# Completion semaphores of the cross-attention context loads in a hand-synchronised decoder-layer kernel

A Trainium2 kernel in raw Bass, reviewed for correctness before it was run.

## The reference

~~~python
import numpy as np
import jax
import jax.numpy as jnp
def _softmax(x, axis=-1):
    return jax.nn.softmax(x, axis=axis)
def _gelu(x):
    return jax.nn.gelu(x, approximate=True)
def _silu(x):
    return jax.nn.silu(x)
def _sigmoid(x):
    return jax.nn.sigmoid(x)
def _layernorm(x, axis=-1, eps=1e-05):
    m = jnp.mean(x, axis=axis, keepdims=True)
    v = jnp.var(x, axis=axis, keepdims=True)
    return (x - m) / jnp.sqrt(v + eps)
def _scatter_add(tgt, idx, src, axis=0):
    return tgt.at[idx].add(src)
def _segment_sum(src, seg, n):
    return jax.ops.segment_sum(src, seg, n)
kernel_name = 'mk_decoder_preln_d1_seqx_r8_2d7449'
def setup_inputs(seed: int=0):
    np.random.seed(seed)
    _w = jnp.asarray
    def _rec_inputs():
        import jax
        import jax.numpy as jnp
        _rk = jax.random.key(seed)
        x = -0.000125 + 0.9999 * jax.random.normal(jax.random.fold_in(_rk, 1), (2, 256, 512), jnp.float32)
        _lenS = 256 - jax.random.randint(jax.random.fold_in(_rk, 7), (2,), 0, max(1, 256 // 4) + 1, jnp.int32)
        _lenS2 = 512 - jax.random.randint(jax.random.fold_in(_rk, 8), (2,), 0, max(1, 512 // 4) + 1, jnp.int32)
        _ctx_4096P = jax.random.normal(jax.random.fold_in(_rk, 11), (2, 16, 512), jnp.float32)
        _ctx_4096c = jax.random.dirichlet(jax.random.fold_in(_rk, 511), 0.3 * jnp.ones((16,), jnp.float32), (2, 512))
        _ctx_4096t = jnp.einsum('bsk,bkd->bsd', _ctx_4096c, _ctx_4096P)
        _ctx_4096t = _ctx_4096t * jax.lax.rsqrt(jnp.mean(jnp.square(_ctx_4096t)) + 1e-12) * 0.953939
        ctx_4096 = -5.72187e-05 + 0.999849 * (_ctx_4096t + 0.3 * jax.random.normal(jax.random.fold_in(_rk, 611), (2, 512, 512), jnp.float32))
        return (x, ctx_4096)
    x, ctx_4096 = _rec_inputs()
    def _L0_attn_setup():
        import jax, jax.numpy as jnp
        import numpy as np
        H_M, P_M, G_M, N_M, K_CONV, CHUNK = (128, 64, 8, 128, 4, 128)
        D_MODEL = 512
        D_INNER = H_M * P_M
        CONV_DIM = D_INNER + 2 * G_M * N_M
        PROJ_DIM = D_INNER + CONV_DIM + H_M
        EPS = 1e-05
        def segsum(x):
            l = x.shape[-1]
            xe = jnp.broadcast_to(x[..., None], x.shape + (l,))
            m1 = jnp.tril(jnp.ones((l, l), dtype=bool), -1)
            s = jnp.cumsum(jnp.where(m1, xe, 0.0), axis=-2)
            m2 = jnp.tril(jnp.ones((l, l), dtype=bool), 0)
            return jnp.where(m2, s, -jnp.inf)
        def causal_conv(x, w, bconv):
            k = w.shape[1]
            s = x.shape[1]
            xp = jnp.pad(x, ((0, 0), (k - 1, 0), (0, 0)))
            y = sum((xp[:, i:i + s, :] * w[:, i] for i in range(k)))
            return y + bconv
        key = jax.random.key(seed)
        ks = jax.random.split(key, 8)
        B_, S = (1, 256)
        sc = 0.02
        return {'x': jax.random.normal(ks[0], (B_, S, D_MODEL), dtype=jnp.float32), 'norm_w': jnp.ones((D_MODEL,), dtype=jnp.float32), 'in_proj_w': jax.random.normal(ks[1], (PROJ_DIM, D_MODEL), dtype=jnp.float32) * sc, 'conv_w': jax.random.normal(ks[2], (CONV_DIM, K_CONV), dtype=jnp.float32) * 0.2, 'conv_b': jnp.zeros((CONV_DIM,), dtype=jnp.float32), 'dt_bias': jax.random.uniform(ks[3], (H_M,), dtype=jnp.float32) * 0.1, 'A_log': jnp.log(1.0 + 15.0 * jax.random.uniform(ks[4], (H_M,), dtype=jnp.float32)), 'Dp': jnp.ones((H_M,), dtype=jnp.float32), 'gnorm_w': jnp.ones((D_INNER,), dtype=jnp.float32), 'out_proj_w': jax.random.normal(ks[5], (D_MODEL, D_INNER), dtype=jnp.float32) * sc}
    _L0_attn_all = _L0_attn_setup()
    _L0_attn_in = {k: v for k, v in _L0_attn_all.items() if k in ('norm_w', 'in_proj_w', 'conv_w', 'conv_b', 'dt_bias', 'A_log', 'Dp', 'gnorm_w', 'out_proj_w')}
    del _L0_attn_all
    def _L0_xattn_setup():
        import jax, jax.numpy as jnp
        import numpy as np
        QMIN = 0.0
        QMAX = 255.0
        def fake_quant(x, scale, zp):
            s = scale.reshape(())
            z = zp.reshape(())
            q = jnp.clip(jnp.round(x / s + z), QMIN, QMAX)
            return (q - z) * s
        key = jax.random.key(seed)
        k1, k2 = jax.random.split(key)
        B, M, K, N = (4, 256, 512, 512)
        x1 = jax.random.normal(k1, (B, M, K), dtype=jnp.float32)
        x2 = jax.random.normal(k2, (B, K, N), dtype=jnp.float32)
        x1_scale = jnp.full((1,), 8.0 / 255.0, dtype=jnp.float32)
        x1_zp = jnp.full((1,), 128.0, dtype=jnp.float32)
        x2_scale = jnp.full((1,), 8.0 / 255.0, dtype=jnp.float32)
        x2_zp = jnp.full((1,), 128.0, dtype=jnp.float32)
        return {'x1': x1, 'x2': x2, 'x1_scale': x1_scale, 'x1_zp': x1_zp, 'x2_scale': x2_scale, 'x2_zp': x2_zp}
    _L0_xattn_all = _L0_xattn_setup()
    _L0_xattn_in = {k: v for k, v in _L0_xattn_all.items() if k in ('x1_scale', 'x1_zp', 'x2_scale', 'x2_zp')}
    del _L0_xattn_all
    def _L0_ffn_setup():
        import jax, jax.numpy as jnp
        import numpy as np
        NUM_EXPERTS = 4
        HIDDEN = 512
        RANK = 8
        ALPHA = 8.0
        SCALE = ALPHA / RANK
        key = jax.random.key(seed)
        ks = jax.random.split(key, 6)
        B, T, H, E, R = (4, 512, HIDDEN, NUM_EXPERTS, RANK)
        x = jax.random.normal(ks[0], (B, T, H), dtype=jnp.float32)
        W_up = jax.random.normal(ks[1], (H, H), dtype=jnp.float32) / np.sqrt(H)
        gate_w = jax.random.normal(ks[2], (E, H), dtype=jnp.float32) / np.sqrt(H)
        expert_bias = jnp.zeros((E,), dtype=jnp.float32)
        lora_A = jax.random.normal(ks[3], (E, R, H), dtype=jnp.float32) / np.sqrt(H)
        lora_B = jax.random.normal(ks[4], (E, H, R), dtype=jnp.float32) * 0.01
        return {'x': x, 'W_up': W_up, 'gate_w': gate_w, 'expert_bias': expert_bias, 'lora_A': lora_A, 'lora_B': lora_B}
    _L0_ffn_all = _L0_ffn_setup()
    _L0_ffn_in = {k: v for k, v in _L0_ffn_all.items() if k in ('W_up', 'gate_w', 'expert_bias', 'lora_A', 'lora_B')}
    del _L0_ffn_all
    return {'x': x, 'ctx_4096': ctx_4096, 'L0_attn_norm_w': _L0_attn_in['norm_w'], 'L0_attn_in_proj_w': _L0_attn_in['in_proj_w'], 'L0_attn_conv_w': _L0_attn_in['conv_w'], 'L0_attn_conv_b': _L0_attn_in['conv_b'], 'L0_attn_dt_bias': _L0_attn_in['dt_bias'], 'L0_attn_A_log': _L0_attn_in['A_log'], 'L0_attn_Dp': _L0_attn_in['Dp'], 'L0_attn_gnorm_w': _L0_attn_in['gnorm_w'], 'L0_attn_out_proj_w': _L0_attn_in['out_proj_w'], 'L0_xattn_x1_scale': _L0_xattn_in['x1_scale'], 'L0_xattn_x1_zp': _L0_xattn_in['x1_zp'], 'L0_xattn_x2_scale': _L0_xattn_in['x2_scale'], 'L0_xattn_x2_zp': _L0_xattn_in['x2_zp'], 'L0_ffn_W_up': _L0_ffn_in['W_up'], 'L0_ffn_gate_w': _L0_ffn_in['gate_w'], 'L0_ffn_expert_bias': _L0_ffn_in['expert_bias'], 'L0_ffn_lora_A': _L0_ffn_in['lora_A'], 'L0_ffn_lora_B': _L0_ffn_in['lora_B']}
def reference(x, ctx_4096, L0_attn_norm_w, L0_attn_in_proj_w, L0_attn_conv_w, L0_attn_conv_b, L0_attn_dt_bias, L0_attn_A_log, L0_attn_Dp, L0_attn_gnorm_w, L0_attn_out_proj_w, L0_xattn_x1_scale, L0_xattn_x1_zp, L0_xattn_x2_scale, L0_xattn_x2_zp, L0_ffn_W_up, L0_ffn_gate_w, L0_ffn_expert_bias, L0_ffn_lora_A, L0_ffn_lora_B):
    import jax
    import jax.numpy as jnp
    def _L0_attn_ref(x, norm_w, in_proj_w, conv_w, conv_b, dt_bias, A_log, Dp, gnorm_w, out_proj_w):
        import jax, jax.numpy as jnp
        import numpy as np
        H_M, P_M, G_M, N_M, K_CONV, CHUNK = (128, 64, 8, 128, 4, 128)
        D_MODEL = 512
        D_INNER = H_M * P_M
        CONV_DIM = D_INNER + 2 * G_M * N_M
        PROJ_DIM = D_INNER + CONV_DIM + H_M
        EPS = 1e-05
        def segsum(x):
            l = x.shape[-1]
            xe = jnp.broadcast_to(x[..., None], x.shape + (l,))
            m1 = jnp.tril(jnp.ones((l, l), dtype=bool), -1)
            s = jnp.cumsum(jnp.where(m1, xe, 0.0), axis=-2)
            m2 = jnp.tril(jnp.ones((l, l), dtype=bool), 0)
            return jnp.where(m2, s, -jnp.inf)
        def causal_conv(x, w, bconv):
            k = w.shape[1]
            s = x.shape[1]
            xp = jnp.pad(x, ((0, 0), (k - 1, 0), (0, 0)))
            y = sum((xp[:, i:i + s, :] * w[:, i] for i in range(k)))
            return y + bconv
        b, s, _ = x.shape
        residual = x
        h = x * jax.lax.rsqrt(jnp.mean(x * x, axis=-1, keepdims=True) + EPS) * norm_w
        proj = jnp.einsum('bsd,od->bso', h, in_proj_w)
        gate = proj[..., :D_INNER]
        hBC = proj[..., D_INNER:D_INNER + CONV_DIM]
        dt = proj[..., D_INNER + CONV_DIM:]
        hBC = jax.nn.silu(causal_conv(hBC, conv_w, conv_b))
        hid = hBC[..., :D_INNER].reshape(b, s, H_M, P_M)
        B = hBC[..., D_INNER:D_INNER + G_M * N_M].reshape(b, s, G_M, N_M)
        C = hBC[..., D_INNER + G_M * N_M:].reshape(b, s, G_M, N_M)
        dt = jax.nn.softplus(dt + dt_bias)
        A = -jnp.exp(A_log)
        pad = -s % CHUNK
        D_res = Dp[None, None, :, None] * hid
        hid_dt = hid * dt[..., None]
        A_full = A[None, None, :] * dt
        def padseq(t):
            return jnp.pad(t, [(0, 0), (0, pad)] + [(0, 0)] * (t.ndim - 2))
        hid_dt, A_full, Bp, Cp = (padseq(hid_dt), padseq(A_full), padseq(B), padseq(C))
        S = s + pad
        c, l = (S // CHUNK, CHUNK)
        hc = hid_dt.reshape(b, c, l, H_M, P_M)
        Ac = A_full.reshape(b, c, l, H_M).transpose(0, 3, 1, 2)
        rep = H_M // G_M
        Bh = jnp.repeat(Bp.reshape(b, c, l, G_M, N_M), rep, axis=3)
        Ch = jnp.repeat(Cp.reshape(b, c, l, G_M, N_M), rep, axis=3)
        A_cs = jnp.cumsum(Ac, axis=-1)
        L = jnp.exp(segsum(Ac))
        M = jnp.einsum('bcihn,bcjhn->bcijh', Ch, Bh) * jnp.transpose(L, (0, 2, 3, 4, 1))
        Y_diag = jnp.einsum('bcijh,bcjhp->bcihp', M, hc)
        decay_states = jnp.exp(A_cs[..., -1:] - A_cs)
        states = jnp.einsum('bclhn,bhcl,bclhp->bchpn', Bh, decay_states, hc)
        A_last = jnp.pad(A_cs[..., -1], ((0, 0), (0, 0), (1, 0)))
        decay_chunk = jnp.exp(segsum(A_last))
        states_cat = jnp.concatenate([jnp.zeros_like(states[:, :1]), states], axis=1)
        prev_states = jnp.einsum('bhij,bjhpn->bihpn', decay_chunk, states_cat)[:, :-1]
        Y_off = jnp.einsum('bclhn,bchpn,bhcl->bclhp', Ch, prev_states, jnp.exp(A_cs))
        y = (Y_diag + Y_off).reshape(b, S, H_M, P_M)[:, :s] + D_res
        y = y.reshape(b, s, D_INNER)
        yg = y * jax.nn.silu(gate)
        gsz = D_INNER // G_M
        ygr = yg.reshape(b, s, G_M, gsz)
        ygr = ygr * jax.lax.rsqrt(jnp.mean(ygr * ygr, axis=-1, keepdims=True) + EPS)
        y = ygr.reshape(b, s, D_INNER) * gnorm_w
        out = jnp.einsum('bsd,od->bso', y, out_proj_w)
        return residual + out
    def _L0_xattn_ref(x1, x2, x1_scale, x1_zp, x2_scale, x2_zp):
        import jax, jax.numpy as jnp
        import numpy as np
        QMIN = 0.0
        QMAX = 255.0
        def fake_quant(x, scale, zp):
            s = scale.reshape(())
            z = zp.reshape(())
            q = jnp.clip(jnp.round(x / s + z), QMIN, QMAX)
            return (q - z) * s
        q1 = fake_quant(x1, x1_scale, x1_zp)
        q2 = fake_quant(x2, x2_scale, x2_zp)
        return jnp.matmul(q1, q2)
    def _L0_ffn_ref(x, W_up, gate_w, expert_bias, lora_A, lora_B):
        import jax, jax.numpy as jnp
        import numpy as np
        NUM_EXPERTS = 4
        HIDDEN = 512
        RANK = 8
        ALPHA = 8.0
        SCALE = ALPHA / RANK
        B, T, H = x.shape
        E = gate_w.shape[0]
        x_flat = x.reshape(-1, H)
        logits = x_flat @ gate_w.T + expert_bias
        top1 = jnp.argmax(logits, axis=-1)
        one_hot = jax.nn.one_hot(top1, E, dtype=x_flat.dtype)
        base_out = jnp.einsum('bth,oh->bto', x, W_up)
        z = jnp.einsum('nh,erh->ner', x_flat, lora_A)
        d = jnp.einsum('ner,ehr->neh', z, lora_B) * SCALE
        delta = jnp.einsum('neh,ne->nh', d, one_hot)
        return base_out + delta.reshape(B, T, H)
    x = x + _L0_attn_ref(_layernorm(x, axis=-1), L0_attn_norm_w, L0_attn_in_proj_w, L0_attn_conv_w, L0_attn_conv_b, L0_attn_dt_bias, L0_attn_A_log, L0_attn_Dp, L0_attn_gnorm_w, L0_attn_out_proj_w)
    x = x + _L0_xattn_ref(_layernorm(x, axis=-1), ctx_4096, L0_xattn_x1_scale, L0_xattn_x1_zp, L0_xattn_x2_scale, L0_xattn_x2_zp)
    x = x + _L0_ffn_ref(_layernorm(x, axis=-1), L0_ffn_W_up, L0_ffn_gate_w, L0_ffn_expert_bias, L0_ffn_lora_A, L0_ffn_lora_B)
    return x
_drawn_inputs = setup_inputs
def setup_inputs(seed=0):
    import zlib
    import numpy as np
    out = dict(_drawn_inputs(seed))
    spreads = {'L0_attn_norm_w': (1.0, 0.2),
     'L0_attn_conv_b': (0.0, 0.1),
     'L0_attn_Dp': (1.0, 0.2),
     'L0_attn_gnorm_w': (1.0, 0.2),
     'L0_ffn_expert_bias': (0.0, 0.8)}
    factors = {'L0_attn_dt_bias': 8.0,
     'L0_attn_A_log': 4.63,
     'L0_ffn_gate_w': 8.0,
     'L0_ffn_lora_A': 8.0,
     'L0_ffn_lora_B': 8.0}
    for name, (base, spread) in spreads.items():
        noise = np.random.default_rng([zlib.crc32(name.encode()), seed]).standard_normal(out[name].shape)
        drawn = base * np.exp(spread * noise) if base else spread * noise
        out[name] = jnp.asarray(drawn.astype(out[name].dtype))
    for name, factor in factors.items():
        out[name] = (out[name] * factor).astype(out[name].dtype)
    return out
~~~

## The kernel before

This version failed with a semaphore race:

~~~text
SemaphoreRace: DVE (I-4274) waits for semaphore $113 ctx_in_s >= 16, which can be met by SP (I-582) (incremented it to 16) and also by SP (I-583) (incremented it to 32): on hardware the wait may pass after either.
~~~

Parts that the change does not touch are left out, as marked.

~~~python
from contextlib import ExitStack
import numpy as np
import concourse.bass as bass
from concourse import mybir
P = 128
D_MODEL = 512
KT = D_MODEL // P
TOK = 512
BLK = TOK // P
SEQS, SEQ = 2, 256
GROUPS = 8
PAIRS = 8
HEADS = 16
HD = 64
TILES = 2 * PAIRS + 2
CONVS = PAIRS + 2
WRING = 3
LEAD = 2
RING = 4
HALF = PAIRS // 2
TAPS = 4
PAD_TILES = 4
ROW = 32
EPS = 1e-5
MASKED = -1e30
EXPERTS, RANK = 4, 8
LORA = EXPERTS * RANK
ROUND = float(2 ** 23)
MID = 128.0
# ... lines 30 to 32 left out
ACT = mybir.ActivationFunctionType
ALU = mybir.AluOpType
AX_X = mybir.AxisListType.X
CREDIT = 2
O_CREDIT = 2 * BLK
A_CREDIT = BLK
def decoder_program(nc, x, w_in, conv_tab, d_tab, gn_tab, nw_tab, dtb_tab, alog_tab, w_out, ctx_in,
                    w_up, w_z, lora_b, consts, acs_rows, out):
    x_blocks = x.rearrange("b (c p) d -> p (b c) d", p=P)
    out_blocks = out.rearrange("b (c p) d -> p (b c) d", p=P)
    ctx_tiles = ctx_in.rearrange("b (k p) n -> p b k n", p=P)
    with ExitStack() as stack:
        def sem(name):
            return stack.enter_context(nc.semaphore(name))
# ... lines 47 to 83 left out
        var_e = put("var_e", [P, BLK], F32)
        rstd_t = put("rstd_t", [P, BLK], F32)
        hid = put("hid", [P, RING, TOK], F32)
        gate = put("gate", [P, RING, TOK], F32)
        b_t = put("b_t", [P, TOK], F32)
        c_t = put("c_t", [P, TOK], F32)
        c_cur = put("c_cur", [P, SEQS, P], F32)
        b_tok = put("b_tok", [P, SEQS, P], F32)
        cb = put("cb", [P, BLK, P], F32)
        rows = put("rows", [ROW + 2, TOK], F32R)
        decay = put("decay", [P, 2, 2, TOK], F32)
        eacs = put("eacs", [P, 2, 2, SEQS, P], F32)
        c_dec = put("c_dec", [P, 2, 2, SEQS, P], F32)
        hc = put("hc", [P, 2, BLK, P], F32)
        hcd = put("hcd", [P, 2, SEQS, P], F32)
        prev = put("prev", [P, 2, SEQS, P], F32)
        y1 = put("y1", [P, TOK], F32)
        yg = put("yg", [P, 2, TOK], F32)
        ysq = put("ysq", [P, 2, TOK], F32)
        ysum = put("ysum", [P, TOK], F32)
        o_part = put("o_part", [P, BLK, D_MODEL], F32)
        cacc = put("cacc", [P, 2, SEQS, SEQ], F32)
        th = put("th", [P, 2, TOK], F32)
        thg = put("thg", [P, TOK], F32)
        wo_raw = put("wo_raw", [P, 2, D_MODEL], F32)
        h_hi = put("h_hi", [P, KT, TOK], F32R)
        h_lo = put("h_lo", [P, KT, TOK], F32R)
        w_raw = put("w_raw", [P, WRING, D_MODEL], F32)
        w_hi = put("w_hi", [P, WRING, D_MODEL], F32R)
        w_lo = put("w_lo", [P, WRING, D_MODEL], F32R)
        y_hi = put("y_hi", [P, PAIRS, TOK], F32R)
        y_lo = put("y_lo", [P, PAIRS, TOK], F32R)
        wo_hi = put("wo_hi", [P, PAIRS, D_MODEL], F32R)
        wo_lo = put("wo_lo", [P, PAIRS, D_MODEL], F32R)
        assert top[0] <= nc.sbuf_usable_end, (top[0], nc.sbuf_usable_end)
        at = [place["y_hi"]]
        xt = put("xt", [P, BLK, D_MODEL], F32, at)
        hs = put("hs", [P, BLK, D_MODEL], F32, at)
        wdt_raw = put("wdt_raw", [P, D_MODEL], F32, at)
        wdt_hi = put("wdt_hi", [P, D_MODEL], F32R, at)
        wdt_lo = put("wdt_lo", [P, D_MODEL], F32R, at)
        dtx = put("dtx", [P, TOK], F32, at)
        ex = put("ex", [P, TOK], F32, at)
        zz = put("zz", [P, 2, TOK], F32, at)
        poly = put("poly", [P, TOK], F32, at)
        dt_h = put("dt_h", [P, TOK], F32, at)
        ac_h = put("ac_h", [P, TOK], F32, at)
        acs_h = put("acs_h", [P, TOK], F32, at)
        acs_hi = put("acs_hi", [P, TOK], F32R, at)
        acs_lo = put("acs_lo", [P, TOK], F32R, at)
        dtd_h = put("dtd_h", [P, SEQS, P], F32, at)
        one_row = put("one_row", [P, P], F32, at)
        nw = put("nw", [P, KT], F32, at)
        dtb = put("dtb", [P, 1], F32, at)
        alog = put("alog", [P, 1], F32, at)
        neg_a = put("neg_a", [P, 1], F32, at)
        ms_e = put("ms_e", [P, BLK], F32, at)
        rms = put("rms", [P, BLK], F32, at)
        both = put("both", [P, BLK], F32, at)
        assert at[0] <= top[0]
        at = [place["h_hi"]]
        ctx_raw = put("ctx_raw", [P, SEQS, KT, D_MODEL], F32, at)
        lvl2 = put("lvl2", [P, SEQS, KT, D_MODEL], BF16, at)
        wup = put("wup", [P, KT, D_MODEL], F32, at)
        wz = put("wz", [P, KT, LORA + EXPERTS], F32, at)
        ones_bf = put("ones_bf", [P, P], BF16, at)
        inv = put("inv", [P, 2], F32, at)
        shift = put("shift", [P, 2], F32, at)
        s12 = put("s12", [P, 4], F32, at)
        rsum = put("rsum", [P, BLK], F32, at)
        assert at[0] <= place["y_hi"]
        at = [place["hid"]]
        n_t = put("n_t", [P, BLK, D_MODEL], F32, at)
        n_tt = put("n_tt", [P, KT, TOK], F32, at)
        assert at[0] <= place["b_t"]
        at = [place["decay"]]
        lvl1 = put("lvl1", [P, BLK, D_MODEL], BF16, at)
        lvl1_t = put("lvl1_t", [P, KT, TOK], BF16, at)
        col = put("col", [P, SEQS, D_MODEL], F32, at)
        lb = put("lb", [LORA, D_MODEL], F32, at)
        zm_t = put("zm_t", [LORA, BLK, P], F32, at)
        zl = put("zl", [P, BLK, LORA + EXPERTS], F32, at)
        lmax = put("lmax", [P, BLK], F32, at)
        hit = put("hit", [P, BLK, EXPERTS], F32, at)
        none_yet = put("none_yet", [P, BLK, EXPERTS], F32, at)
        zm = put("zm", [P, BLK, LORA], F32, at)
        assert at[0] <= place["y1"]
        ps_p = [stack.enter_context(nc.psum_tensor(f"ps_p{i}", [P, TOK], F32)) for i in range(2)]
        ps_a = stack.enter_context(nc.psum_tensor("ps_a", [P, 2, TOK], F32))
        ps_t = stack.enter_context(nc.psum_tensor("ps_t", [P, TOK], F32))
        ps_y = stack.enter_context(nc.psum_tensor("ps_y", [P, TOK], F32))
        ps_o = stack.enter_context(nc.psum_tensor("ps_o", [P, TOK], F32))
        ps_x = stack.enter_context(nc.psum_tensor("ps_x", [P, TOK], F32))
        x_in = [sem(f"x_in{b}") for b in range(BLK)]
        tabs_in = sem("tabs_in")
        wdt_in = sem("wdt_in")
        w_in_s = [sem(f"w_in{i}") for i in range(WRING)]
        wo_in_s = [sem(f"wo_in{i}") for i in range(2)]
        rows_out = sem("rows_out")
        rows_in = sem("rows_in")
        ctx_in_s = sem("ctx_in_s")
        ffn_in = sem("ffn_in")
        stored = sem("stored")
        pool_pre = sem("pool_pre")
        vec_pre = sem("vec_pre")
        act_pre = sem("act_pre")
        pe_pre = sem("pe_pre")
        w_hi_made = sem("w_hi_made")
        w_lo_made = sem("w_lo_made")
        proj_made = sem("proj_made")
        tapped = sem("tapped")
        conved = sem("conved")
        conv_tanh = sem("conv_tanh")
        silu_made = sem("silu_made")
        gate_tanh = sem("gate_tanh")
        gate_made = sem("gate_made")
        conv_tab_set = sem("conv_tab_set")
        out_tab_set = sem("out_tab_set")
        head_tabs = sem("head_tabs")
        hid_turned = sem("hid_turned")
        acs_spread = sem("acs_spread")
        acs_masked = sem("acs_masked")
        e_made = sem("e_made")
        l_made = sem("l_made")
        hc_made = sem("hc_made")
        hcd_made = sem("hcd_made")
        m_made = sem("m_made")
        c_copied = sem("c_copied")
        cdec_made = sem("cdec_made")
        state_made = sem("state_made")
        prev_made = sem("prev_made")
        y_made = sem("y_made")
        y1_made = sem("y1_made")
        yg_made = sem("yg_made")
        ysq_made = sem("ysq_made")
        ysum_made = sem("ysum_made")
        y_hi_made = sem("y_hi_made")
        y_lo_made = sem("y_lo_made")
        b_turned = sem("b_turned")
        btok_made = sem("btok_made")
        cb_made = sem("cb_made")
        cb_kept = sem("cb_kept")
        wo_hi_made = sem("wo_hi_made")
        wo_lo_made = sem("wo_lo_made")
        ss_summed = sem("ss_summed")
        ss_kept = sem("ss_kept")
        rstd_made = sem("rstd_made")
        o_made = sem("o_made")
        o_kept = sem("o_kept")
        o_added = sem("o_added")
        vec_chain = sem("vec_chain")
        scales_set = sem("scales_set")
        lvl2_made = sem("lvl2_made")
        var_set = sem("var_set")
        rstd_set = sem("rstd_set")
        lvl1_made = sem("lvl1_made")
        lvl1_turned = sem("lvl1_turned")
        lvl1_kept = sem("lvl1_kept")
        col_summed = sem("col_summed")
        row_summed = sem("row_summed")
        rows_kept = sem("rows_kept")
        x_made = sem("x_made")
        n_made = sem("n_made")
        n_turned = sem("n_turned")
        n_kept = sem("n_kept")
        z_made = sem("z_made")
        z_kept = sem("z_kept")
        zm_made = sem("zm_made")
        zm_turned = sem("zm_turned")
        zmt_kept = sem("zmt_kept")
        f_made = sem("f_made")
        out_made = sem("out_made")
        def past(eng, s, count):
            if isinstance(count, int) and count < 1:
                return
            eng.wait_ge(s, count)
        def following(g, u, by):
            return (g + (u + by) // PAIRS, (u + by) % PAIRS)
        def exists(last, u, by):
            return not last or u + by < PAIRS
        def run_steps(eng, step):
            for u in range(HALF):
                step(0, u, False, u)
            with eng.Fori(0, GROUPS - 1) as g:
                for u in range(HALF, PAIRS):
                    step(g, u, False, None)
                for u in range(HALF):
                    step(g + 1, u, False, None)
            for u in range(HALF, PAIRS):
                step(GROUPS - 1, u, True, None)
        def projects(u, last, first):
            return exists(last, u, LEAD) and (first is None or u + LEAD >= RING)
        def hid_tile(u):
            return 2 + 2 * u
        def gate_tile(u):
            return 3 + 2 * u
        def conv_of(t):
            return t if t < 2 else 1 + t // 2
        def free_slot(g, u):
            return O_CREDIT + 2 * BLK * g - (BLK if u < HALF else 0)
        def turn_bank(k):
            return ps_t if k % 2 == 0 else ps_y
        def turn_bank_bf(k):
            return turn_bank(k)[:, 0:TOK // 2].bitcast(BF16)
        last_group = GROUPS - 1
        block = stack.enter_context(nc.Block())
        @block.sync
        def _(sp):
            def load_w(p, t):
                past(sp, w_lo_made, TILES * p + t - WRING + 1)
                sp.dma_start(w_raw[:, t % WRING, :],
                             w_in[bass.ds(TILES * p + t, 1)].rearrange("o p d -> p (o d)")
                             ).then_inc(w_in_s[t % WRING], 16)
            def load_wo(g, u):
                past(sp, wo_lo_made, CREDIT + PAIRS * g + u - 1)
                sp.dma_start(wo_raw[:, u % 2, :],
                             w_out[bass.ds(PAIRS * g + u, 1)].rearrange("o p d -> p (o d)")
                             ).then_inc(wo_in_s[u % 2], 16)
            def load_rows(g, u):
                past(sp, acs_spread, PAIRS * g + u)
                for h in range(2):
                    sp.dma_start(rows[ROW * h:ROW * h + 2, :].bitcast(F32),
                                 acs_rows[:, bass.ds(PAIRS * g + u, 1), h].rearrange("s o t -> s (o t)")
                                 ).then_inc(rows_in, 16)
            for b in range(BLK):
                sp.dma_start(xt[:, b], x_blocks[:, b]).then_inc(x_in[b], 16)
            sp.dma_start(wdt_raw[:], w_in[TILES * GROUPS]).then_inc(wdt_in, 16)
            for dst, src in ((nw, nw_tab), (dtb, dtb_tab), (alog, alog_tab), (conv_all, conv_tab)):
                sp.dma_start(dst[:], src).then_inc(tabs_in, 16)
            for t in range(WRING):
                load_w(0, t)
            for dst, src in ((d_all, d_tab), (gn_all, gn_tab)):
                sp.dma_start(dst[:], src).then_inc(tabs_in, 16)
            sp.dma_start(cst[:], consts.to_broadcast([P, 8])).then_inc(tabs_in, 16)
            load_w(0, 3)
            load_w(0, 4)
            sp.wait_ge(vec_pre, V_ACS_SPLIT)
            for i, part in enumerate((acs_hi, acs_lo)):
                sp.dma_start(acs_rows[i].rearrange("q h t -> (q h) t"), part[:].bitcast(F32)
                             ).then_inc(rows_out, 16)
            load_w(0, 5)
            load_w(0, 6)
            sp.wait_ge(rows_out, 32)
            load_rows(0, 0)
            for t in range(2, 2 + 2 * RING):
                load_w(0, t + 5)
            load_wo(0, 0)
            load_wo(0, 1)
            load_rows(0, 1)
            def step(g, u, last, first):
                if first != 0 and exists(last, u, 1):
                    load_rows(*following(g, u, 1))
                if projects(u, last, first):
                    load_w(*weights_ahead(g, u, 0))
                if exists(last, u, 2):
                    load_wo(*following(g, u, 2))
                if projects(u, last, first):
                    load_w(*weights_ahead(g, u, 1))
                    if u == 5 and not last or u == 6:
                        load_w(*weights_ahead(g, u, 2))
            def weights_ahead(g, u, i):
                p, v = following(g, u, LEAD)
                t = hid_tile(v) + i - (1 if u == 6 else 0)
                return p, t + 5
            run_steps(sp, step)
            sp.wait_ge(proj_made, TILES * GROUPS)
            sp.wait_ge(w_lo_made, TILES * GROUPS + 2)
            for s_w in range(WRING):
                sp.wait_ge(w_in_s[s_w], 16 * ((TILES * GROUPS + 4 - s_w) // WRING + 1))
            for b in range(SEQS):
                sp.dma_start(ctx_raw[:, b], ctx_tiles[:, b]).then_inc(ctx_in_s, 16)
            sp.dma_start(wup[:], w_up).then_inc(ffn_in, 16)
            sp.dma_start(wz[:], w_z).then_inc(ffn_in, 16)
            sp.wait_ge(y_made, CREDIT + PAIRS * GROUPS)
            sp.dma_start(lb[:], lora_b).then_inc(ffn_in, 16)
            for b in range(BLK):
                sp.wait_ge(out_made, b + 1)
                sp.dma_start(out_blocks[:, b], acc[:, b, :]).then_inc(stored, 16)
            sp.wait_ge(stored, 16 * BLK)
        @block.gpsimd
        def _(pool):
            nc.gpsimd.memset(half_f[:], -0.5).then_inc(pool_pre, 1)
            for i, ap in enumerate((ident, ident_bf, mask_bf)):
                nc.gpsimd.memset(ap[:], 0.0).then_inc(pool_pre, 1)
            nc.gpsimd.memset(ones_f[:], 1.0).then_inc(pool_pre, 1)
            nc.gpsimd.memset(one_row[:], 1.0).then_inc(pool_pre, 1)
            pool.wait_ge(pool_pre, 6)
            for ap in (ident, ident_bf):
                nc.gpsimd.affine_select(out=ap[:], in_=ap[:], compare_op=ALU.not_equal, fill=1.0, base=0,
                                        pattern=[[-1, P]], channel_multiplier=1).then_inc(pool_pre, 1)
            nc.gpsimd.affine_select(out=mask_bf[:], in_=mask_bf[:], compare_op=ALU.is_ge, fill=MASKED,
                                    base=0, pattern=[[0, BLK], [1, P]],
                                    channel_multiplier=-1).then_inc(pool_pre, 1)
            pool.sem_inc(cdec_made, CREDIT)
            pool.sem_inc(y_lo_made, CREDIT)
            pool.wait_ge(vec_pre, V_VAR)
            nc.gpsimd.tensor_tensor(rstd_t[:], var_e[:], half_f[:], ALU.pow).then_inc(pool_pre, 1)
            pool.wait_ge(vec_pre, V_MS)
            nc.gpsimd.tensor_tensor(rms[:], ms_e[:], half_f[:], ALU.pow).then_inc(pool_pre, 1)
            def c_decayed(g, u):
                if u == 0:
                    pool.wait_ge(c_copied, g + 1)
                pool.wait_ge(e_made, PAIRS * g + u + 1)
                pool.wait_ge(y_made, CREDIT + PAIRS * g + u - 1)
                for h in range(2):
                    ins = nc.gpsimd.tensor_tensor(c_dec[:, u % 2, h], eacs[:, u % 2, h], c_cur[:], ALU.mult)
                ins.then_inc(cdec_made, 1)
            def low_part(g, u):
                pool.wait_ge(y_hi_made, PAIRS * g + u + 1)
                pool.wait_ge(o_made, free_slot(g, u))
                nc.gpsimd.tensor_tensor(y_lo[:, u, :], yg[:, u % 2, :], y_hi[:, u, :].bitcast(F32),
                                        ALU.subtract).then_inc(y_lo_made, 1)
            def norm(g):
                pool.wait_ge(ss_kept, g + 1)
                pool.wait_ge(o_added, A_CREDIT + 2 * BLK * g)
                nc.gpsimd.tensor_tensor(rstd_g[:], ss_g[:], half_f[:], ALU.pow).then_inc(rstd_made, 1)
            c_decayed(0, 0)
            def step(g, u, last, first):
                if exists(last, u, 1):
                    c_decayed(*following(g, u, 1))
                low_part(g, u)
                if u == 0 and first is None:
                    norm(g - 1)
            run_steps(pool, step)
            norm(last_group)
            for i in range(2 * SEQS):
                s = slice(2 * (i % SEQS), 2 * (i % SEQS) + 2)
                pool.wait_ge(var_set, i + 1)
                nc.gpsimd.tensor_tensor(rstd_t[:, s], var_e[:, s], half_f[:, 0:2],
                                        ALU.pow).then_inc(rstd_set, 1)
        @block.scalar
        def _(act):
            act.sem_inc(ysq_made, CREDIT)
            act.sem_inc(prev_made, CREDIT)
            act.wait_ge(tabs_in, 16 * 7)
            nc.scalar.activation(neg_a[:], alog[:], ACT.Exp).then_inc(act_pre, 1)
            act.wait_ge(wdt_in, 16)
            nc.scalar.activation(wdt_hi[:], wdt_raw[:], ACT.Copy).then_inc(act_pre, 1)
            def hi_part(p, t):
                act.wait_ge(w_in_s[t % WRING], 96 * p + 16 * (t // WRING + 1))
                past(act, proj_made, TILES * p + t - WRING + 1)
                nc.scalar.activation(w_hi[:, t % WRING, :], w_raw[:, t % WRING, :],
                                     ACT.Copy).then_inc(w_hi_made, 1)
            hi_part(0, 0)
            hi_part(0, 1)
            for k in range(KT):
                act.wait_ge(pe_pre, k + 1)
                nc.scalar.activation(h_hi[:, k, :], turn_bank(k)[:], ACT.Copy,
                                     scale=nw[:, k:k + 1]).then_inc(act_pre, 1)
            act.wait_ge(vec_pre, V_DTX)
            nc.scalar.activation(ex[:], dtx[:], ACT.Abs).then_inc(act_pre, 1)
            act.wait_ge(act_pre, 7)
            nc.scalar.activation(ex[:], ex[:], ACT.Exp, scale=-1.0).then_inc(act_pre, 1)
            def tap(p, t):
                i = conv_of(t)
                act.wait_ge(proj_made, TILES * p + t + 1)
                past(act, silu_made, CONVS * p + i - 1)
                nc.scalar.activation(cacc[:, i % 2].rearrange("c b t -> c (b t)"), ps_p[t % 2][:],
                                     ACT.Identity, bias=conv_g[:, i, TAPS:TAPS + 1],
                                     scale=conv_g[:, i, TAPS - 1:TAPS]).then_inc(tapped, 1)
            def tanh_conv(p, t):
                i = conv_of(t)
                act.wait_ge(conved, 3 * (CONVS * p + i) + 3)
                nc.scalar.activation(th[:, i % 2, :], cacc[:, i % 2].rearrange("c b t -> c (b t)"),
                                     ACT.Tanh).then_inc(conv_tanh, 1)
            def tanh_gate(p, u):
                act.wait_ge(proj_made, TILES * p + gate_tile(u) + 1)
                past(act, gate_made, PAIRS * p + u)
                nc.scalar.activation(thg[:], ps_p[1][:], ACT.Tanh, scale=0.5).then_inc(gate_tanh, 1)
            def exp_rows(g, u):
                act.wait_ge(acs_spread, PAIRS * g + u + 1)
# ... lines 455 to 844 left out
        def _(dve):
# ... lines 846 to 1030 left out
            def head_tables(g):
                h = bass.ds(HEADS * g, HEADS)
                nc.vector.tensor_copy(nacs_g[:], nacs_all[:, :, h])
                nc.vector.tensor_copy(dt_g[:], dt_all[:, :, h])
                nc.vector.tensor_copy(dtd_g[:], dtd_all[:, :, h]).then_inc(head_tabs, 1)
                dve.wait_ge(head_tabs, g + 1)
            def out_tables(g):
                past(dve, y1_made, PAIRS * g)
                dve.wait_ge(wo_lo_made, CREDIT + PAIRS * g)
                nc.vector.tensor_copy(d_g[:], d_all[:, bass.ds(g, 1)].rearrange("c o u -> c (o u)"))
                nc.vector.tensor_copy(gn_g[:], gn_all[:, bass.ds(g, 1)].rearrange("c o u -> c (o u)")
                                      ).then_inc(out_tab_set, 1)
                dve.wait_ge(out_tab_set, g + 1)
            for t in (0, 1):
                lo_part(0, t + 2)
                conv(0, t)
                silu(0, t)
            lo_part(0, 4)
            dve.wait_ge(act_pre, 10)
            n = mark(nc.vector.tensor_tensor(
                dtd_h[:], dtd_h[:], dt_h[:].rearrange("h (b c t) -> h b c t", b=SEQS, c=2)[:, :, 0, :],
                ALU.mult))
            assert n == V_DTD, n
            conv(0, 2)
            lo_part(0, 5)
            silu(0, 2)
            dve.wait_ge(pe_pre, 7)
            mark(nc.vector.tensor_copy(dt_all[:].rearrange("t b h -> t (b h)"), ps_t[:]))
            dve.wait_ge(pe_pre, 8)
            mark(nc.vector.tensor_copy(dtd_all[:].rearrange("t b h -> t (b h)"), ps_x[:, 0:2 * P]))
            dve.wait_ge(act_pre, 11)
            dve.wait_ge(vec_pre, pre[0])
            n = mark(nc.vector.tensor_copy(ones_f[:, 1:2], ones_f[:, 0:1]))
            assert n == V_TOK, n
            head_tables(0)
            silu_gate(0, 0)
            keep_cb(0)
            tokens_hid(0, 0)
            mix(0, 0)
            for b in range(SEQS, BLK):
                mark(nc.vector.tensor_tensor(acc[:, b, :], acc[:, b, :], xt[:, b, :], ALU.add))
            for u in range(1, RING):
                lo_part(0, hid_tile(u) + 2)
                conv(0, hid_tile(u))
                lo_part(0, hid_tile(u) + 3)
                silu(0, hid_tile(u))
                silu_gate(0, u)
            def step(g, u, last, first):
                near = exists(last, u, 1)
                ahead = projects(u, last, first)
                p, v = following(g, u, LEAD)
                nxt = following(g, u, 1)
                if u == 0:
                    out_tables(g)
                if u == 7 and near:
                    keep_cb(nxt[0])
                    head_tables(nxt[0])
                elif near:
                    tokens_hid(*nxt)
                gated(g, u)
                if u == 7 and near:
                    tokens_hid(*nxt)
                if near:
                    mix(*nxt)
                if u == 6 and ahead:
                    lo_part(p, 3)
                    conv(p, 1)
                if ahead:
                    lo_part(p, hid_tile(v) + 2)
                    conv(p, hid_tile(v))
                add_squares(g, u)
                if ahead:
                    lo_part(p, hid_tile(v) + 3)
                if u == 6 and ahead:
                    silu(p, 1)
                if ahead:
                    silu(p, hid_tile(v))
                lo_part_out(g, u)
                if u == 0 and first is None:
                    keep_squares(g - 1)
                if ahead:
                    silu_gate(p, v)
                if u == 5 and not last:
                    lo_part(g + 1, 2)
                    conv_table(g + 1)
                    conv(g + 1, 0)
                    silu(g + 1, 0)
                if u < HALF and first is None:
                    add_out(g - 1, u)
                if last and u >= 6:
                    context_levels(u - 6)
            done = [0]
            def note(ins):
                ins.then_inc(vec_chain, 1)
                done[0] += 1
            def chain():
                dve.wait_ge(vec_chain, done[0])
            def context_levels(s):
                if s == 0:
                    scales()
                dve.wait_ge(ctx_in_s, 16 * (s + 1))
                v = ctx_raw[:, s]
                note(nc.vector.tensor_scalar(v, v, inv[:, 1:2], cst[:, 3:4], ALU.mult, ALU.add))
                chain()
                note(nc.vector.tensor_scalar(v, v, 0.0, 255.0, ALU.max, ALU.min))
                chain()
                nc.vector.tensor_scalar(lvl2[:, s], v, ROUND, -(ROUND + MID), ALU.add, ALU.add
                                        ).then_inc(lvl2_made, 1)
            def scales():
                dve.wait_ge(proj_made, TILES * GROUPS)
                dve.wait_ge(w_lo_made, TILES * GROUPS + 2)
                dve.wait_ge(w_in_s[(TILES * GROUPS + 4) % WRING], 16 * ((TILES * GROUPS + 4) // WRING + 1))
                dve.wait_ge(w_in_s[(TILES * GROUPS + 3) % WRING], 16 * ((TILES * GROUPS + 3) // WRING + 1))
                dve.wait_ge(w_in_s[(TILES * GROUPS + 2) % WRING], 16 * ((TILES * GROUPS + 2) // WRING + 1))
                note(nc.vector.memset(ones_bf[:], 1.0))
                note(nc.vector.reciprocal(inv[:, 0:1], cst[:, 0:1]))
                note(nc.vector.reciprocal(inv[:, 1:2], cst[:, 2:3]))
                note(nc.vector.tensor_scalar(shift[:, 0:1], cst[:, 1:2], -1.0, MID, ALU.mult, ALU.add))
                note(nc.vector.tensor_scalar(shift[:, 1:2], cst[:, 3:4], -1.0, MID, ALU.mult, ALU.add))
                note(nc.vector.tensor_tensor(s12[:, 0:1], cst[:, 0:1], cst[:, 2:3], ALU.mult))
                chain()
                note(nc.vector.tensor_tensor(s12[:, 1:2], s12[:, 0:1], shift[:, 0:1], ALU.mult))
                note(nc.vector.tensor_tensor(s12[:, 2:3], s12[:, 0:1], shift[:, 1:2], ALU.mult))
                chain()
                note(nc.vector.scalar_tensor_tensor(out=s12[:, 3:4], in0=s12[:, 1:2], scalar=float(D_MODEL),
                                                    in1=shift[:, 1:2], op0=ALU.mult, op1=ALU.mult))
                chain()
            run_steps(dve, step)
            for s in range(SEQS):
                dve.wait_ge(col_summed, s + 1)
                note(nc.vector.tensor_scalar(col[:, s, :], ps_p[s][:], s12[:, 1:2], s12[:, 3:4], ALU.mult,
                                             ALU.add))
            assert done[0] == C_COL, done[0]
            keep_squares(last_group)
            def variances(s):
                pair = (2 * s, 2 * s + 1)
                for b in pair:
                    note(nc.vector.bn_stats(stats[:, b, :], acc[:, b, :]))
                chain()
                for b in pair:
                    note(nc.vector.bn_aggr(mv[:, b, :], stats[:, b, :]))
                chain()
                nc.vector.tensor_scalar_add(var_e[:, 2 * s:2 * s + 2], mv[:, 2 * s:2 * s + 2, 1], EPS
                                            ).then_inc(var_set, 1)
            for s in range(SEQS):
                pair = (2 * s, 2 * s + 1)
                for b in pair:
                    add_out(last_group, b)
                dve.wait_ge(o_added, A_CREDIT + 2 * BLK * last_group + 2 * pair[1] + 2)
                variances(s)
            for s in range(SEQS):
                pair = (2 * s, 2 * s + 1)
                dve.wait_ge(rstd_set, s + 1)
                for b in pair:
                    note(nc.vector.tensor_scalar(n_t[:, b, :], acc[:, b, :], mv[:, b, 0:1],
                                                 rstd_t[:, b:b + 1], ALU.subtract, ALU.mult))
                chain()
                for b in pair:
                    note(nc.vector.tensor_scalar(n_t[:, b, :], n_t[:, b, :], inv[:, 0:1], cst[:, 1:2],
                                                 ALU.mult, ALU.add))
                chain()
                for b in pair:
                    note(nc.vector.tensor_scalar(n_t[:, b, :], n_t[:, b, :], 0.0, 255.0, ALU.max, ALU.min))
                chain()
                for b in pair:
                    nc.vector.tensor_scalar(lvl1[:, b, :], n_t[:, b, :], ROUND, -(ROUND + MID), ALU.add,
                                            ALU.add).then_inc(lvl1_made, 1)
            x_banks = [ps_o, ps_a[:, 0, :], ps_a[:, 1, :], ps_p[0]]
            for s in range(SEQS):
                pair = (2 * s, 2 * s + 1)
                dve.wait_ge(row_summed, s + 1)
                nc.vector.tensor_scalar(rsum[:, 2 * s:2 * s + 2], ps_x[:, 2 * s:2 * s + 2], s12[:, 2:3], None,
                                        ALU.mult).then_inc(rows_kept, 1)
                dve.wait_ge(rows_kept, s + 1)
                for b in pair:
                    note(nc.vector.scalar_tensor_tensor(out=acc[:, b, :], in0=col[:, s, :],
                                                        scalar=rsum[:, b:b + 1], in1=acc[:, b, :],
                                                        op0=ALU.add, op1=ALU.add))
                chain()
                for b in pair:
                    dve.wait_ge(x_made, b + 1)
                    note(nc.vector.scalar_tensor_tensor(out=acc[:, b, :], in0=x_banks[b][:],
                                                        scalar=s12[:, 0:1], in1=acc[:, b, :],
                                                        op0=ALU.mult, op1=ALU.add))
                chain()
                variances(s)
            for s in range(SEQS):
                dve.wait_ge(rstd_set, SEQS + s + 1)
                for b in (2 * s, 2 * s + 1):
                    nc.vector.tensor_scalar(n_t[:, b, :], acc[:, b, :], mv[:, b, 0:1],
                                            rstd_t[:, b:b + 1], ALU.subtract, ALU.mult).then_inc(n_made, 1)
            nz = LORA + EXPERTS
            for s in range(SEQS):
                pair = slice(2 * s, 2 * s + 2)
                dve.wait_ge(z_made, s + 1)
                nc.vector.tensor_copy(zl[:, pair].rearrange("t b z -> t (b z)"),
                                      ps_x[:, 2 * s * nz:2 * (s + 1) * nz]).then_inc(z_kept, 1)
                dve.wait_ge(z_kept, s + 1)
                logits = zl[:, pair, LORA:nz]
                note(nc.vector.tensor_tensor(logits, logits, cst[:, 4:8].unsqueeze(1).to_broadcast(
                    [P, 2, EXPERTS]), ALU.add))
# ... lines 1232 to 1258 left out
G_CONST = 9
V_VAR = 2 * BLK + 1
V_WDT = V_VAR + 1
V_MS = V_WDT + 4
V_HS = V_MS + BLK + 1
V_HLO = V_HS + BLK + 2
V_DTX = V_HLO + KT
V_ACS = V_DTX + 2 + 5 + 6 + 4 + BLK
V_ACS_SPLIT = V_ACS + 2
V_DTD = V_ACS_SPLIT + 1
V_TOK = V_DTD + 3
PE_ACS_T = 6
C_COL = 9 + 2 * SEQS + SEQS
def kernel(**inputs):
# ... lines 1273 to 1291 left out
    arrays = {
# ... lines 1293 to 1300 left out
        "w_out": a["L0_attn_out_proj_w"].T.reshape(GROUPS * PAIRS, P, D_MODEL),
        "ctx_in": a["ctx_4096"],
        "w_up": a["L0_ffn_W_up"].T.reshape(KT, P, D_MODEL).transpose(1, 0, 2),
        "w_z": np.concatenate([a["L0_ffn_lora_A"].reshape(LORA, D_MODEL), a["L0_ffn_gate_w"]]).T.reshape(
# ... lines 1305 to 1311 left out
    for name, value in arrays.items():
        value = np.ascontiguousarray(value)
        feeds["in_" + name] = value
        args.append(nc.dram_tensor("in_" + name, value.shape, F32, kind="ExternalInput").ap())
    acs_rows = nc.dram_tensor("acs_rows", (2, GROUPS * PAIRS, 2, TOK), F32, kind="Internal").ap()
    out = nc.dram_tensor("out", a["x"].shape, F32, kind="ExternalOutput").ap()
# ... lines 1318 to 1321 left out
~~~

## The change

The kernel runs one decoder layer (Mamba-style mixer, quantised cross product with a context, LoRA-expert FFN) with hand-placed semaphores on all five engines. The context arrives as two DMAs, one per sequence, into SBUF that the projection operands no longer need. The vector engine quantises each sequence at the end of the last two mixer steps. This version gives each of the two loads its own semaphore, so that quantising a sequence waits for exactly the load that brings it.

~~~diff
--- before.py
+++ after.py
@@ -180,9 +180,9 @@
         w_in_s = [sem(f"w_in{i}") for i in range(WRING)]
         wo_in_s = [sem(f"wo_in{i}") for i in range(2)]
         rows_out = sem("rows_out")
         rows_in = sem("rows_in")
-        ctx_in_s = sem("ctx_in_s")
+        ctx_in = [sem(f"ctx_in{s}") for s in range(SEQS)]
         ffn_in = sem("ffn_in")
         stored = sem("stored")
         pool_pre = sem("pool_pre")
         vec_pre = sem("vec_pre")
@@ -350,9 +350,9 @@
             sp.wait_ge(w_lo_made, TILES * GROUPS + 2)
             for s_w in range(WRING):
                 sp.wait_ge(w_in_s[s_w], 16 * ((TILES * GROUPS + 4 - s_w) // WRING + 1))
             for b in range(SEQS):
-                sp.dma_start(ctx_raw[:, b], ctx_tiles[:, b]).then_inc(ctx_in_s, 16)
+                sp.dma_start(ctx_raw[:, b], ctx_tiles[:, b]).then_inc(ctx_in[b], 16)
             sp.dma_start(wup[:], w_up).then_inc(ffn_in, 16)
             sp.dma_start(wz[:], w_z).then_inc(ffn_in, 16)
             sp.wait_ge(y_made, CREDIT + PAIRS * GROUPS)
             sp.dma_start(lb[:], lora_b).then_inc(ffn_in, 16)
@@ -1127,9 +1127,9 @@
                 dve.wait_ge(vec_chain, done[0])
             def context_levels(s):
                 if s == 0:
                     scales()
-                dve.wait_ge(ctx_in_s, 16 * (s + 1))
+                dve.wait_ge(ctx_in[s], 16)
                 v = ctx_raw[:, s]
                 note(nc.vector.tensor_scalar(v, v, inv[:, 1:2], cst[:, 3:4], ALU.mult, ALU.add))
                 chain()
                 note(nc.vector.tensor_scalar(v, v, 0.0, 255.0, ALU.max, ALU.min))
~~~

## The check

The check is the build for the chip, then a run in the instruction-level simulator with its race detector on. The run must end, and the outputs must be finite and agree with the reference within bounds. The ways it can end:

A. it passes
B. a data race: two accesses to the same memory (SBUF, PSUM or DRAM) that nothing orders, a PSUM bank conflict among them
C. a semaphore race: a wait that different increments can meet, or an increment or clear that is not ordered with a wait and can change what the wait sees
D. deadlock or hang: instructions wait on each other for ever, whether the build finds the cycle, the simulator stops, or the run times out
E. NaN or inf turns up in an output or on the way
F. wrong values: finite, but they differ from the reference by more than the check allows
G. a read of memory that was never written or still holds another tile's data, or an access out of bounds
H. the build refuses the kernel: no space, an operand or instruction that the hardware rules do not allow, or a check of the builder such as low-precision accumulation
I. the chip stops the program with an error

## The review, before the run

**The changed semaphore.** Both loads used to add 16 to one semaphore, and neither waited for the other. A wait for 16 could therefore be met by either load, or by a mix of both. The Trainium skill's "DMA: Bandwidth & Descriptors" page describes this: a load's 16 comes from engines that finish independently, so where a wait asks for only part of the total, each load in flight needs its own semaphore. Now `sp.dma_start(ctx_raw[:, b], ctx_tiles[:, b]).then_inc(ctx_in[b], 16)` runs once per `b`. `dve.wait_ge(ctx_in[s], 16)` runs once per `s`, from `context_levels(u - 6)` with u = 6 and 7 in the last group only. Each semaphore has one increment and one wait value, so the reported race is gone.

**Name reuse.** `ctx_in` is also the parameter holding the DRAM tensor. `ctx_tiles = ctx_in.rearrange(...)` is evaluated before the rebinding, and the DMA reads `ctx_tiles`. The shown code does not use the parameter again. No use of `ctx_in_s` remains in the shown code. One more semaphore fits: the old one was number 113 and fewer than about 90 follow it, against 256.

**Memory under the loads.**
- `ctx_raw` is 16384 bytes per partition, exactly `h_hi` plus `h_lo`. SP waits for `proj_made` at 144, so PE has finished reading them.
- `lvl2` (8192 bytes) covers `w_raw` and `w_hi` slot 0; `wup` covers the rest of `w_hi` and two slots of `w_lo`.
- The last `load_w` is tile 148. The per-slot waits come to 16·50, 16·50 and 16·49, matching tiles 0..147, 1..148 and 2..146.
- `lo_part` ends at tile 145, so `w_lo_made >= 146` covers it. `scales()` repeats these waits on DVE before writing `ones_bf`, `inv` and `s12`.
- DVE works on `ctx_raw[:, 0]` while load 1 may still be landing in `ctx_raw[:, 1]`. The halves are disjoint.

**Deadlock around the loads.** SP reaches them after its own steps. Projection work and weight splitting end in step 5 of the last group, so DVE's wait in step 6 does not block what SP waits for. `mix` for the last pair is issued before that wait.

**Counts.** `scales` notes 9, `context_levels` 2×2 and the column terms 2, which gives 15 = `C_COL`. `stored` waits for all four stores. `tabs_in` has seven loads against 16·7.

**Tail ordering.**
- `lb` lands over `c_dec` only after `y_made` reaches its final count.
- `col` overlays `eacs`; DVE writes it after its last `gated` step, which follows the last `y`.
- `var_e`, `rstd_t` and `mv` are reused only after `rstd_set` and `vec_chain` waits.
- Column sums reuse `ps_p`. DVE's `lvl2_made` follows the last `silu_gate`, so a PE wait on it covers the readers.

**Numerics.** Adding 2^23 rounds to integer, and subtracting 2^23+128 leaves -128..127, exact in bf16. The `shift`/`s12` terms rebuild (q1-z1)(q2-z2) summed over 512.

**Least trust.** The earlier failure may have hidden faults that come later, and the PE and ACT tail code is not shown. Two places matter. First, `ffn_in` is shared by `wup`, `wz` and `lb`, and `lb` does not wait for the first two. A hidden wait for 16 or 32 would be the same race again, while a wait for 48 is sound. Second, DVE waits for `col_summed` before `keep_squares(last_group)` and the last `add_out`. PE must therefore issue the column sums before any last-group output block that needs those. The `C_COL` bookkeeping suggests that this order was planned. Nothing shown contradicts either.

Chances: A 0.69, B 0.07, C 0.09, D 0.05, E 0.01, F 0.05, G 0.02, H 0.02, I 0.00.

Forecast: A

## The result

The version passed the check.

## Why

**What decides.** The version before stopped on one complaint: the DVE wait `ctx_in_s >= 16` "can be met by SP (I-582) (incremented it to 16) and also by SP (I-583) (incremented it to 32)". The change touches only that semaphore, its two increments and its wait, and the check then passes. So that semaphore was the fault reported, and nothing else in the kernel fails this check.

**The context loads.** SP issues `sp.dma_start(ctx_raw[:, b], ctx_tiles[:, b]).then_inc(ctx_in[b], 16)` once for each of two values of `b`. DVE runs `dve.wait_ge(ctx_in[s], 16)` once for each `s`, at u = 6 and u = 7 of the last group. Each semaphore goes from 0 to 16 by one load, so a wait for 16 can only mean that load.

Two slips would have undone this (not run). With the old threshold `16 * (s + 1)` kept, the second wait would ask for 32 on a semaphore that only reaches 16. With both loads incrementing `ctx_in[0]`, the old race would return.

**The name.** `ctx_in` was the DRAM parameter and becomes a list. `ctx_tiles = ctx_in.rearrange("b (k p) n -> p b k n", p=P)` is evaluated before the rebinding, and the load uses `ctx_tiles`. Had that line stood below the rebinding, it would have called `rearrange` on a list.

**No cycle through the loads.** In SP's order, the context loads follow all its steps and the waits on `proj_made`, `w_lo_made` and `w_in_s`. In DVE's order, the first wait on `ctx_in` closes step u = 6 of the last group.
- The last `load_wo`, in SP's step u = 5, waits for `wo_lo_made` at 2 + 56 + 7 - 1 = 64. That is the credit of 2 plus 62 tiles. By the order of the calls, DVE's `lo_part_out` of step u = 5 makes the 62nd, though its body and the line that gives the credit are left out.
- `proj_made` at 144 and `w_lo_made` at 146 are served by work that DVE has passed by the end of step u = 5.
- The last `load_rows` feeds the last pair, and DVE calls `mix(*nxt)` for that pair in step u = 6 before `context_levels`.

So nothing visible that SP needs lies behind DVE's wait.

**Overlaid memory.** `ctx_raw` takes 16384 bytes, exactly `h_hi` plus `h_lo`, whose projection readers are finished at `proj_made` 144. `lvl2` lies over `w_raw` and one slot of `w_hi`. Tiles 146 to 148 are loaded into `w_raw` but never split, so no `w_lo_made` count covers their landing. The three `w_in_s` waits, at 16·50, 16·50 and 16·49, do. `scales()` repeats them on DVE before `lvl2` is written. SP passes its waits before it issues the context loads that DVE awaits, so either engine's waits order `lvl2` after the tiles. One tile fewer for slot 1 on both engines would leave tile 148, the last loaded, without a `w_in_s` wait that covers its landing (not run).

**Rounding.** The clamp to 0..255 comes before adding 2^23 and subtracting 2^23 + 128. The result is an integer in -128..127, exact in bf16. The kernel multiplies by a reciprocal where the reference divides. The pass shows that any difference stays within the bounds on the inputs used.

**What stays open.** The bodies of PE, of most of ACT and of DVE helpers such as `lo_part_out` are left out. The count at which `ffn_in` is awaited, and the order of the column sums against the last output blocks, are not shown. The pass shows that neither was reported as a race or a hang, but not which line secures it.

## On a chip

The Trainium skill's "DMA: Bandwidth & Descriptors" page supports the change for a chip: each of the two context loads has its own semaphore, and the wait is for the full 16. Whether values that fall close to a rounding boundary of the quantiser reach the same level on a chip as in the simulator is open; nothing shown measures it.

## The review in hindsight

The review was right, and the deciding step was "Each semaphore has one increment and one wait value", backed by where each `context_levels` call stands. Seeing that the `ctx_tiles` line stands before the rebinding closed a new risk that the rename brought.

Two steps were thinner than they read. The deadlock paragraph says that projection and weight splitting end in step 5 and that `mix` for the last pair comes before the wait, and stops there. SP also passes `load_wo` and `load_rows` waits before the context loads. `past(sp, wo_lo_made, CREDIT + PAIRS * g + u - 1)` had to be worked out as well: its last call asks for 64, which by the order of the calls DVE's step u = 5 supplies. The conclusion stands, but the path was not fully traced.

"The `C_COL` bookkeeping suggests that this order was planned" is weak evidence. `C_COL` is a count of DVE notes, 9 + 4 + 2 = 15, and says nothing about when PE issues the column sums. Leaving that place, and the shared `ffn_in`, as open risks with a share of the chances was the better treatment.

## What to carry to other kernels

When several DMAs in flight share one semaphore, a wait for part of the total does not say which load has landed. Give each load its own semaphore, or wait only for the whole sum. After such a split, check that every threshold matches what that semaphore's own loads supply, that each index on the increment side matches the wait side, and that a reused name is not needed later in its old meaning. Then list every wait the issuing engine passes before the loads, and find what serves each one ahead of the consumer's wait.
